# A change to a kernel

A Trainium2 kernel in Tile for eight cores. Each change is traced through the code before it is run; then its result is given, and at the end why.

## The reference

~~~python
import numpy as np
import jax
import jax.numpy as jnp
def _softmax(x, axis=-1):
    return jax.nn.softmax(x, axis=axis)
def _gelu(x):
    return jax.nn.gelu(x, approximate=True)
def _silu(x):
    return jax.nn.silu(x)
def _sigmoid(x):
    return jax.nn.sigmoid(x)
def _layernorm(x, axis=-1, eps=1e-05):
    m = jnp.mean(x, axis=axis, keepdims=True)
    v = jnp.var(x, axis=axis, keepdims=True)
    return (x - m) / jnp.sqrt(v + eps)
def _scatter_add(tgt, idx, src, axis=0):
    return tgt.at[idx].add(src)
def _segment_sum(src, seg, n):
    return jax.ops.segment_sum(src, seg, n)
kernel_name = 'mk_prb_d1_jaxref_r8_962966'
def setup_float32(seed: int=0):
    np.random.seed(seed)
    _w = jnp.asarray
    def _L0_attn_setup():
        import jax, jax.numpy as jnp
        import numpy as np
        import math
        D_MODEL, N_HEADS, D_K, D_C, D_HR = (128, 8, 128, 32, 32)
        B, S = (4, 256)
        key = jax.random.key(0)
        ks = jax.random.split(key, 17)
        def lin(k, fan_in, fan_out):
            lim = 1.0 / math.sqrt(fan_in)
            kw, kb = jax.random.split(k)
            W = jax.random.uniform(kw, (fan_in, fan_out), jnp.float32, -lim, lim)
            b = jax.random.uniform(kb, (fan_out,), jnp.float32, -lim, lim)
            return (W, b)
        W_DQ, b_DQ = lin(ks[0], D_MODEL, D_C)
        W_UQ, b_UQ = lin(ks[1], D_C, N_HEADS * D_K)
        W_DKV, b_DKV = lin(ks[2], D_MODEL, D_C)
        W_UK, b_UK = lin(ks[3], D_C, N_HEADS * D_K)
        W_UV, b_UV = lin(ks[4], D_C, N_HEADS * D_K)
        W_QR, b_QR = lin(ks[5], D_C, N_HEADS * D_HR)
        W_KR, b_KR = lin(ks[6], D_MODEL, D_HR)
        W_O, b_O = lin(ks[7], N_HEADS * D_K, D_MODEL)
        h_t = jax.random.normal(ks[8], (B, S, D_MODEL), jnp.float32)
        return {'h_t': h_t, 'W_DQ': W_DQ, 'b_DQ': b_DQ, 'W_UQ': W_UQ, 'b_UQ': b_UQ, 'W_DKV': W_DKV, 'b_DKV': b_DKV, 'W_UK': W_UK, 'b_UK': b_UK, 'W_UV': W_UV, 'b_UV': b_UV, 'W_QR': W_QR, 'b_QR': b_QR, 'W_KR': W_KR, 'b_KR': b_KR, 'W_O': W_O, 'b_O': b_O}
    _L0_attn_in = _L0_attn_setup()
    def _L0_ffn_setup():
        import jax, jax.numpy as jnp
        import numpy as np
        B, S, D, E, F, TOP_K = (4, 256, 128, 8, 512, 2)
        key = jax.random.key(0)
        k0, k1, k2, k3 = jax.random.split(key, 4)
        init = lambda k, shape, fan: (jax.random.normal(k, shape, jnp.float32) / np.sqrt(fan)).astype(jnp.float32)
        return {'x': jax.random.normal(k0, (B, S, D), jnp.float32), 'gate_w': init(k1, (D, E), D), 'w1': init(k2, (E, D, F), D), 'b1': jnp.zeros((E, F), jnp.float32), 'w2': init(k3, (E, F, D), F), 'b2': jnp.zeros((E, D), jnp.float32)}
    _L0_ffn_in = _L0_ffn_setup()
    _d = {'L0_attn_h_t': _L0_attn_in['h_t'], 'L0_attn_W_DQ': _L0_attn_in['W_DQ'], 'L0_attn_b_DQ': _L0_attn_in['b_DQ'], 'L0_attn_W_UQ': _L0_attn_in['W_UQ'], 'L0_attn_b_UQ': _L0_attn_in['b_UQ'], 'L0_attn_W_DKV': _L0_attn_in['W_DKV'], 'L0_attn_b_DKV': _L0_attn_in['b_DKV'], 'L0_attn_W_UK': _L0_attn_in['W_UK'], 'L0_attn_b_UK': _L0_attn_in['b_UK'], 'L0_attn_W_UV': _L0_attn_in['W_UV'], 'L0_attn_b_UV': _L0_attn_in['b_UV'], 'L0_attn_W_QR': _L0_attn_in['W_QR'], 'L0_attn_b_QR': _L0_attn_in['b_QR'], 'L0_attn_W_KR': _L0_attn_in['W_KR'], 'L0_attn_b_KR': _L0_attn_in['b_KR'], 'L0_attn_W_O': _L0_attn_in['W_O'], 'L0_attn_b_O': _L0_attn_in['b_O'], 'L0_ffn_gate_w': _L0_ffn_in['gate_w'], 'L0_ffn_w1': _L0_ffn_in['w1'], 'L0_ffn_b1': _L0_ffn_in['b1'], 'L0_ffn_w2': _L0_ffn_in['w2'], 'L0_ffn_b2': _L0_ffn_in['b2']}
    _x0 = _d['L0_attn_h_t']
    _d['L0_attn_h_t'] = jax.random.normal(jax.random.fold_in(jax.random.key(0), 1), (4, 1024, 128), dtype=_x0.dtype)
    del _x0
    return _d
def reference_float32(L0_attn_h_t, L0_attn_W_DQ, L0_attn_b_DQ, L0_attn_W_UQ, L0_attn_b_UQ, L0_attn_W_DKV, L0_attn_b_DKV, L0_attn_W_UK, L0_attn_b_UK, L0_attn_W_UV, L0_attn_b_UV, L0_attn_W_QR, L0_attn_b_QR, L0_attn_W_KR, L0_attn_b_KR, L0_attn_W_O, L0_attn_b_O, L0_ffn_gate_w, L0_ffn_w1, L0_ffn_b1, L0_ffn_w2, L0_ffn_b2):
    def _L0_attn_ref(h_t, W_DQ, b_DQ, W_UQ, b_UQ, W_DKV, b_DKV, W_UK, b_UK, W_UV, b_UV, W_QR, b_QR, W_KR, b_KR, W_O, b_O):
        import jax, jax.numpy as jnp
        import numpy as np
        import math
        D_MODEL, N_HEADS, D_K, D_C, D_HR = (128, 8, 128, 32, 32)
        B, S = (4, 256)
        b, s, _ = h_t.shape
        c_q = h_t @ W_DQ + b_DQ
        c_kv = h_t @ W_DKV + b_DKV
        q_c = (c_q @ W_UQ + b_UQ).reshape(b, s, N_HEADS, D_K).transpose(0, 2, 1, 3)
        k_c = (c_kv @ W_UK + b_UK).reshape(b, s, N_HEADS, D_K).transpose(0, 2, 1, 3)
        v_c = (c_kv @ W_UV + b_UV).reshape(b, s, N_HEADS, D_K).transpose(0, 2, 1, 3)
        q_r = (c_q @ W_QR + b_QR).reshape(b, s, N_HEADS, D_HR).transpose(0, 2, 1, 3)
        k_r = (h_t @ W_KR + b_KR)[:, None, :, :]
        k_r = jnp.broadcast_to(k_r, (b, N_HEADS, s, D_HR))
        q = jnp.concatenate([q_c, q_r], axis=-1)
        k = jnp.concatenate([k_c, k_r], axis=-1)
        scale = 1.0 / math.sqrt(D_K + D_HR)
        scores = jnp.einsum('bhsd,bhtd->bhst', q, k) * scale
        attn = jax.nn.softmax(scores, axis=-1)
        o = jnp.einsum('bhst,bhtd->bhsd', attn, v_c)
        o = o.transpose(0, 2, 1, 3).reshape(b, s, N_HEADS * D_K)
        return o @ W_O + b_O
    def _L0_ffn_ref(x, gate_w, w1, b1, w2, b2):
        import jax, jax.numpy as jnp
        import numpy as np
        B, S, D, E, F, TOP_K = (4, 256, 128, 8, 512, 2)
        b, s, d = x.shape
        e = gate_w.shape[1]
        xf = x.reshape(-1, d)
        t = xf.shape[0]
        logits = xf @ gate_w
        top_w, top_idx = jax.lax.top_k(logits, TOP_K)
        top_w = jax.nn.softmax(top_w.astype(jnp.float32), axis=-1).astype(x.dtype)
        combine = jnp.zeros((t, e), x.dtype).at[jnp.arange(t)[:, None], top_idx].add(top_w)
        h = jax.nn.gelu(jnp.einsum('td,edf->tef', xf, w1) + b1, approximate=False)
        y = jnp.einsum('tef,efd->ted', h, w2) + b2
        out = jnp.einsum('ted,te->td', y, combine)
        return out.reshape(b, s, d)
    x = L0_attn_h_t
    xn = _layernorm(x, axis=-1)
    x = x + _L0_attn_ref(xn, L0_attn_W_DQ, L0_attn_b_DQ, L0_attn_W_UQ, L0_attn_b_UQ, L0_attn_W_DKV, L0_attn_b_DKV, L0_attn_W_UK, L0_attn_b_UK, L0_attn_W_UV, L0_attn_b_UV, L0_attn_W_QR, L0_attn_b_QR, L0_attn_W_KR, L0_attn_b_KR, L0_attn_W_O, L0_attn_b_O) + _L0_ffn_ref(xn, L0_ffn_gate_w, L0_ffn_w1, L0_ffn_b1, L0_ffn_w2, L0_ffn_b2)
    return x
_drawn_inputs = setup_float32
def setup_float32(seed=0):
    import zlib
    import numpy as np
    out = dict(_drawn_inputs(seed))
    spreads = {'L0_ffn_b1': (0.0, 0.8), 'L0_ffn_b2': (0.0, 0.72)}
    factors = {'L0_attn_W_DQ': 8.0,
     'L0_attn_b_DQ': 8.0,
     'L0_attn_W_UQ': 8.0,
     'L0_attn_b_UQ': 8.0,
     'L0_attn_W_DKV': 8.0,
     'L0_attn_b_DKV': 4.722,
     'L0_attn_W_UK': 8.0,
     'L0_attn_b_UK': 64.0,
     'L0_attn_W_UV': 3.744,
     'L0_attn_W_QR': 8.0,
     'L0_attn_b_QR': 8.0,
     'L0_attn_W_KR': 8.0,
     'L0_attn_b_KR': 64.0,
     'L0_attn_b_O': 19.569,
     'L0_attn_b_UV': 6.191}
    for name, (base, spread) in spreads.items():
        noise = np.random.default_rng([zlib.crc32(name.encode()), seed]).standard_normal(out[name].shape)
        drawn = base * np.exp(spread * noise) if base else spread * noise
        out[name] = jnp.asarray(drawn.astype(out[name].dtype))
    for name, factor in factors.items():
        out[name] = (out[name] * factor).astype(out[name].dtype)
    return out
def setup_inputs():
    return {k: jnp.asarray(v).astype(jnp.bfloat16) for k, v in setup_float32(0).items()}
def reference(**inputs):
    out = reference_float32(**{k: v.astype(jnp.float32) for k, v in inputs.items()})
    return jax.tree.map(lambda v: v.astype(jnp.bfloat16), out)
~~~

## The kernel

This version passes the check below.

~~~python
import concourse.bass as bass
import concourse.tile as tile
from concourse import mybir
from concourse.masks import make_identity
F32 = mybir.dt.float32
BF = mybir.dt.bfloat16
FP16 = mybir.dt.float16
AF = mybir.ActivationFunctionType
ALU = mybir.AluOpType
AX = mybir.AxisListType
EN = mybir.EngineType
NH = 8
MSC = 64.0
BIG = 3.0e38
N1 = 12
S1_SLOTS = (3, 4, 5, 6, 7, 8, 9, 11, 13, 15)
def input_shard_spec():
    return {"L0_attn_h_t": (("core_a", "core_b"), None, None)}
def kernel(tc, ins, outs):
    nc = tc.nc
    with (
        tc.sbuf_pool(name="cst", bufs=1) as cst,
        tc.sbuf_pool(name="wrk", bufs=1) as wrk,
        tc.psum_pool(name="ps", bufs=1) as ps,
        tc.manual_schedule(engines={EN.PE, EN.Activation, EN.DVE, EN.Pool, EN.SP}),
    ):
        body(tc, nc, ins, outs[0], cst, wrk, ps)
def body(tc, nc, ins, out, cst, wrk, ps):
    x = ins["L0_attn_h_t"]
    W = {k[8:]: v for k, v in ins.items() if k.startswith("L0_attn_") and k != "L0_attn_h_t"}
    G = {k[7:]: v for k, v in ins.items() if k.startswith("L0_ffn_")}
    def row(v):
        return v[:].rearrange("(o n) -> o n", o=1)
    def big():
        return ps.tile([128, 2, 512], F32, name="big", tag="big", bufs=2)
    def sp(dt=F32):
        return ps.tile([128, 2, 512 if dt == F32 else 1024], dt, name="sp", tag="sp", bufs=2)
    nc.scalar.preload_act_table(AF.Sqrt)
    xa = cst.tile([128, 8, 128], BF, name="xa")
    uqk = cst.tile([65, 1024], BF, name="uqk")
    wk = cst.tile([128, 64], BF, name="wk")
    wqr = cst.tile([33, 256], BF, name="wqr")
    wdq = cst.tile([128, 128], BF, name="wdq")
    cqbb = cst.tile([128, 1], BF, name="cqbb")
    gw = cst.tile([128, 8], BF, name="gw")
    w1 = cst.tile([128, 8, 512], BF, name="w1")
    w2 = cst.tile([128, 8, 4, 128], BF, name="w2")
    b1r = cst.tile([8, 512], BF, name="b1r")
    b2c = cst.tile([33, 128], FP16, name="b2c")
    b2r = cst.tile([8, 128], BF, name="b2r")
    uv = cst.tile([32, 1024], BF, name="uv")
    wo = cst.tile([128, 8, 128], BF, name="wo")
    buvr = cst.tile([8, 128], BF, name="buvr")
    bdkv = cst.tile([128, 1], BF, name="bdkv")
    bo = cst.tile([1, 128], BF, name="bo")
    idb = cst.tile([128, 128], BF, name="idb")
    idh = cst.tile([128, 128], FP16, name="idh")
    idm = cst.tile([128, 128], BF, name="idm")
    nc.gpsimd.dma_start(out=wqr[0:32, :], in_=W["W_QR"][:, :])
    nc.gpsimd.dma_start(out=uqk[32:33, :], in_=row(W["b_UQ"]))
    make_identity(nc, idb[:])
    nc.gpsimd.memset(cqbb[:], 0.0)
    nc.gpsimd.memset(wdq[:], 0.0)
    nc.scalar.dma_start(out=uqk[0:32, :], in_=W["W_UQ"][:, :])
    nc.scalar.dma_start(out=uqk[33:65, :], in_=W["W_UK"][:, :])
    pid = nc.sync.partition_id()
    half = pid % 2
    xf = x[0]
    nc.sync.dma_start(out=xa[:, 0:4, :], in_=xf[bass.ds(half * 512, 512), :].rearrange("(p t) d -> p t d", p=128))
    nc.sync.dma_start(out=xa[:, 4:8, :], in_=xf[bass.ds((1 - half) * 512, 512), :].rearrange("(p t) d -> p t d", p=128))
    nc.sync.dma_start(out=wk[:, 0:32], in_=W["W_DKV"][:, :])
    nc.sync.dma_start(out=wk[:, 32:64], in_=W["W_KR"][:, :])
    nc.gpsimd.dma_start(out=wqr[32:33, :], in_=row(W["b_QR"]))
    nc.gpsimd.dma_start(out=b1r[:], in_=G["b1"][:, :])
    nc.gpsimd.dma_start(out=wdq[:, 0:32], in_=W["W_DQ"][:, :])
    for r in (0, 64):
        nc.gpsimd.dma_start(out=cqbb[r : r + 32, :], in_=W["b_DQ"][:].rearrange("(n o) -> n o", o=1))
    nc.gpsimd.dma_start(out=gw[:], in_=G["gate_w"][:, :])
    for e in (slice(0, 2), slice(2, 5), slice(5, 8)):
        nc.sync.dma_start(out=w1[:, e, :], in_=G["w1"][e].rearrange("e d f -> d e f"))
        nc.sync.dma_start(out=w2[:, e, :, :], in_=G["w2"][e].rearrange("e (p c) d -> p e c d", p=128))
    nc.sync.dma_start(out=uv[:], in_=W["W_UV"][:, :])
    nc.sync.dma_start(out=wo[:], in_=W["W_O"][:, :].rearrange("(h p) d -> p h d", p=128))
    nc.sync.dma_start(out=buvr[:], in_=W["b_UV"][:].rearrange("(h p) -> h p", p=128))
    nc.sync.dma_start(out=b2r[:], in_=G["b2"][:, :])
    nc.sync.dma_start(out=bo[:], in_=row(W["b_O"]))
    for r in range(4):
        nc.sync.dma_start(out=bdkv[32 * r : 32 * r + 32, :], in_=W["b_DKV"][:].rearrange("(n o) -> n o", o=1))
    gts = cst.tile([64, 8, 64], FP16, name="gts")
    nc.vector.memset(gts[:], 0.0)
    combh = cst.tile([128, 4, 33], FP16, name="combh")
    nc.vector.memset(combh[:], 0.0)
    nc.vector.memset(combh[:, :, 32:33], 1.0)
    nc.vector.memset(b2c[:], 0.0)
    nc.vector.tensor_copy(idh[:], idb[:])
    nc.vector.tensor_scalar(idm[:], idb[:], -1.0 / MSC, None, op0=ALU.mult)
    kb = cst.tile([128, 1], F32, name="kb")
    nc.vector.tensor_tensor(kb[:], idb[:, 33:34], idb[:, 97:98], op=ALU.add)
    nc.vector.tensor_scalar(kb[:], kb[:], MSC, None, op0=ALU.mult)
    cqb = cst.tile([128, 1], F32, name="cqb")
    nc.vector.tensor_tensor(cqb[:], idb[:, 32:33], idb[:, 96:97], op=ALU.add)
    mt = cst.tile([128, 16, 128], BF, name="mt")
    nc.vector.memset(mt[:, 0:4, :].rearrange("p a b -> p (a b)"), 0.0)
    cv = cst.tile([128, 8, 33], BF, name="cv")
    eps = cst.tile([128, 1], F32, name="eps")
    nc.vector.memset(eps[:], 1e-5)
    def warm(dst, n):
        for _ in range(n):
            nc.tensor.matmul(dst, lhsT=idb[:], rhs=idb[:], start=True, stop=True, skip_group_check=True)
    xn = cst.tile([128, 8, 128], FP16, name="xn")
    xnT = cst.tile([128, 1024], FP16, name="xnT")
    uqkT = cst.tile([128, 8, 66], BF, name="uqkT")
    wkT = cst.tile([64, 128], BF, name="wkT")
    hk = cst.tile([128, 512], FP16, name="hk")
    b1T = cst.tile([128, 4, 8], F32, name="b1T")
    st6 = cst.tile([128, 8, 6], F32, name="st6")
    mv = cst.tile([128, 8, 2], F32, name="mv")
    rs = cst.tile([128, 8], F32, name="rs")
    nb = cst.tile([128, 8], F32, name="nb")
    def stats(t):
        nc.vector.bn_stats(out=st6[:, t, :], in_=xa[:, t, :])
    def aggr(t):
        nc.vector.bn_aggr(out=mv[:, t, :], in_=st6[:, t, :])
    def std(g):
        q = slice(4 * g, 4 * g + 4)
        nc.scalar.activation(rs[:, q], mv[:, q, 1], AF.Sqrt, bias=eps[:, 0:1])
    def rstd(g):
        q = slice(4 * g, 4 * g + 4)
        nc.vector.reciprocal(rs[:, q], rs[:, q])
    def norm(t):
        nc.vector.tensor_scalar(xn[:, t, :], xa[:, t, :], mv[:, t, 0:1], rs[:, t : t + 1], op0=ALU.subtract, op1=ALU.mult)
    wm = sp()
    warm(wm[:, 0, 0:128], 12)
    pt = sp(BF)
    for h in range(NH):
        nc.tensor.transpose(pt[:, 0, 66 * h : 66 * h + 65], uqk[0:65, h * 128 : (h + 1) * 128], idb[0:65, 0:65])
    warm(wm[:, 0, 0:128], 6)
    ptv = pt[:, 0, 0:528].rearrange("p (h c) -> p h c", h=8)
    nc.scalar.copy(uqkT[:, :, 0:65], ptv[:, :, 0:65])
    for t in range(4):
        stats(t)
    for t in range(4):
        aggr(t)
    std(0)
    gt = big()
    gtv = gt[0:64, 0, 0:272].rearrange("p (h c) -> p h c", h=8)
    for h in range(NH):
        nc.tensor.matmul(gtv[0:32, h, 0:33], lhsT=uqkT[:, h, 33:65], rhs=uqkT[:, h, 0:33], start=True, stop=True, skip_group_check=True)
    for h in range(NH):
        nc.tensor.matmul(gtv[32:64, h, 0:33], lhsT=wqr[0:33, 32 * h : 32 * h + 32], rhs=idb[0:33, 0:33], start=True, stop=True, skip_group_check=True)
    nc.tensor.transpose(pt[0:64, 1, 0:128], wk[:], idb[:])
    nc.scalar.copy(gts[:, :, 0:33], gtv[:, :, 0:33])
    nc.scalar.copy(wkT[:], pt[0:64, 1, 0:128])
    for t in (4, 5):
        stats(t)
    rstd(0)
    stats(6)
    for t in range(4):
        norm(t)
    stats(7)
    for t in range(4, 8):
        aggr(t)
    px = sp(FP16)
    for t in range(2):
        nc.tensor.transpose(px[:, 0, t * 128 : (t + 1) * 128], xn[:, t, :], idh[:])
    nc.tensor.matmul(gt[:, 1, :], lhsT=wkT[:], rhs=gts[:].rearrange("p h c -> p (h c)"), start=True, stop=True)
    for t in range(2, 4):
        nc.tensor.transpose(px[:, 0, t * 128 : (t + 1) * 128], xn[:, t, :], idh[:])
    for c in range(4):
        nc.tensor.transpose(pt[:, 1, 256 + 8 * c : 264 + 8 * c], b1r[:, c:512:4], idb[0:8, 0:8])
    nc.vector.tensor_copy(xnT[:, 0:512], px[:, 0, 0:512])
    std(1)
    nc.scalar.preload_act_table(AF.Gelu)
    nc.scalar.copy(b1T[:].rearrange("p c e -> p (c e)"), pt[:, 1, 256:288])
    nc.scalar.mul(hk[:], gt[:, 1, :], 1.0 / float(160.0) ** 0.5)
    rstd(1)
    norm(4)
    norm(5)
    nc.gpsimd.tensor_copy(wdq[:, 64:96], wdq[:, 0:32])
    nc.gpsimd.tensor_tensor(cqb[:], cqb[:], cqbb[:], op=ALU.add)
    q = slice(6, 8)
    nc.gpsimd.tensor_tensor(nb[:, q], mv[:, q, 0], rs[:, q], op=ALU.mult)
    nc.gpsimd.tensor_scalar(nb[:, q], nb[:, q], -1.0, None, op0=ALU.mult)
    for t in (6, 7):
        nc.gpsimd.tensor_scalar(xn[:, t, :], xa[:, t, :], rs[:, t : t + 1], nb[:, t : t + 1], op0=ALU.mult, op1=ALU.add)
    cq = cst.tile([128, 512], FP16, name="cq")
    kp = cst.tile([128, 4, 1024], FP16, name="kp")
    units = [(st, p) for st in range(4) for p in range(4)]
    pms, qms, pts, ss, us, fin, hts = {}, {}, {}, {}, {}, {}, {}
    def keys_mm(p):
        pk = big()
        for g in range(2):
            nc.tensor.matmul(pk[:, g, :], lhsT=hk[:, p * 128 : (p + 1) * 128], rhs=xnT[:, g * 512 : (g + 1) * 512], start=True, stop=True)
        return pk
    def keys(p):
        pk = keys_mm(p)
        nc.scalar.activation(kp[:, p, :].rearrange("p (g t) -> p g t", g=2), pk[:], AF.Identity, bias=kb[:, 0:1])
    def s1_step(k):
        st, p = units[k // 2]
        g, u = k % 2, k // 2
        s = sp()
        for a in range(2):
            r = slice(64 * a, 64 * a + 64)
            nc.tensor.matmul(s[:, a, :], lhsT=cq[r, st * 128 : (st + 1) * 128], rhs=kp[r, p, g * 512 : (g + 1) * 512], start=True, stop=True)
        if k % 4 == 0:
            pms[u // 2] = wrk.tile([128, 2, 2, 2], F32, name="pm", tag="pm", bufs=4)
        pm = pms[u // 2]
        nc.vector.tensor_reduce(out=pm[:, u % 2, g, :], in_=s[:], axis=AX.X, op=ALU.max)
        if k % 4 == 3:
            nc.vector.tensor_tensor(mt[:, u - 1 : u + 1, 33:128:64], pm[:, :, 0, :], pm[:, :, 1, :], op=ALU.max)
    def caq(i, m):
        pq = m[:, 1, 0:256].rearrange("p (b s) -> p b s", b=2)
        for b in range(2):
            nc.tensor.matmul(pq[:, b, :], lhsT=mt[:, 2 * i + b, :], rhs=idm[:], start=True, stop=True, skip_group_check=True)
        st = i // 2
        qm = wrk.tile([128, 2, 128], FP16, name="qm", tag="qm", bufs=4)
        nc.vector.tensor_tensor(qm[:], pq, cq[:, st * 128 : (st + 1) * 128].unsqueeze(1).to_broadcast([128, 2, 128]), op=ALU.add)
        qms[2 * i], qms[2 * i + 1] = qm[:, 0, :], qm[:, 1, :]
    def up(h):
        e = h // 2
        ph = big()
        for b in range(2):
            c = 2 * (h % 2) + b
            nc.tensor.matmul(ph[:, b, :], lhsT=w1[:, e, c:512:4], rhs=xnT[:, 0:512], start=True, stop=True)
        for b in range(2):
            c = 2 * (h % 2) + b
            ht = wrk.tile([128, 512], BF, name="ht", tag="ht", bufs=14)
            nc.scalar.activation(ht[:], ph[:, b, :], AF.Gelu, bias=b1T[:, c, e : e + 1])
            hts[e, c] = ht
    lg = cst.tile([128, 4, 8], F32, name="lg")
    top = cst.tile([128, 4, 8], F32, name="top")
    sel = cst.tile([128, 4, 8], F32, name="sel")
    mid = cst.tile([128, 4], F32, name="mid")
    comb = cst.tile([128, 4, 8], F32, name="comb")
    combT = cst.tile([33, 512], FP16, name="combT")
    acc = cst.tile([128, 4, 128], F32, name="acc")
    pys = {}
    def down(h):
        e, q = h // 2, 2 * (h % 2)
        py = sp()
        for t in (0, 1):
            for c in range(4):
                nc.tensor.matmul(py[:, 0, 128 * t : 128 * t + 128], lhsT=hts[e, c][:, (q + t) * 128 : (q + t + 1) * 128], rhs=w2[:, e, c, :], start=(c == 0), stop=(c == 3), skip_group_check=True)
        yw = wrk.tile([128, 2, 128], F32, name="yw", tag="yw", bufs=3)
        nc.vector.tensor_tensor(yw[:], py[:, 0, 0:256].rearrange("p (t d) -> p t d", t=2), comb[:, q : q + 2, e].unsqueeze(2).to_broadcast([128, 2, 128]), op=ALU.mult)
        nc.gpsimd.tensor_tensor(acc[:, q : q + 2, :], acc[:, q : q + 2, :], yw[:], op=ALU.add)
    def gate_mm():
        pg = sp()[:, 0, 0:32].rearrange("p (t e) -> p t e", t=4)
        for t in range(4):
            nc.tensor.matmul(pg[:, t, :], lhsT=xnT[:, t * 128 : (t + 1) * 128], rhs=gw[:], start=True, stop=True, skip_group_check=True)
        nc.vector.tensor_copy(lg[:], pg)
    def router_a():
        for t in range(4):
            nc.vector.max(out=top[:, t, :], in_=lg[:, t, :])
        nc.vector.tensor_tensor(mid[:], top[:, :, 0], top[:, :, 1], op=ALU.add)
        nc.vector.memset(top[:, :, 2:8], BIG)
        nc.vector.tensor_scalar(mid[:], mid[:], 0.5, None, op0=ALU.mult)
        for t in range(4):
            nc.vector.match_replace(out=sel[:, t, :], in_to_replace=top[:, t, :], in_values=lg[:, t, :], imm_value=-BIG)
        nc.vector.tensor_tensor(comb[:], lg[:], mid[:].unsqueeze(2).to_broadcast([128, 4, 8]), op=ALU.subtract)
    def router_b():
        nc.scalar.activation(comb[:], comb[:], AF.Tanh)
        nc.gpsimd.tensor_scalar(sel[:], sel[:], -BIG, None, op0=ALU.is_equal)
        nc.gpsimd.tensor_scalar(comb[:], comb[:], 0.5, 0.5, op0=ALU.mult, op1=ALU.add)
        nc.gpsimd.tensor_tensor(comb[:], comb[:], sel[:], op=ALU.mult)
        nc.gpsimd.tensor_copy(combh[:, :, 0:8], comb[:])
    def router_T():
        pcT = sp(FP16)[0:33, 0, 0:512]
        for t in range(4):
            nc.tensor.transpose(pcT[:, t * 128 : (t + 1) * 128], combh[:, t, :], idh[:])
        nc.scalar.copy(combT[:], pcT)
    def values():
        pv = sp()[:, 0, 0:256].rearrange("p (t c) -> p t c", t=8)
        for t in range(8):
            nc.tensor.matmul(pv[:, t, :], lhsT=xnT[:, t * 128 : (t + 1) * 128], rhs=wk[:, 0:32], start=True, stop=True, skip_group_check=True)
        nc.scalar.copy(cv[:, :, 0:32], pv)
    u0 = big()
    q0 = sp()
    def gelu(ph, b, h):
        e, c = h // 2, 2 * (h % 2) + b
        ht = wrk.tile([128, 512], BF, name="ht", tag="ht", bufs=14)
        nc.scalar.activation(ht[:], ph[:, b, :], AF.Gelu, bias=b1T[:, c, e : e + 1])
        hts[e, c] = ht
    nc.tensor.matmul(u0[:, 0, :], lhsT=w1[:, 0, 0:512:4], rhs=xnT[:, 0:512], start=True, stop=True)
    gelu(u0, 0, 0)
    nc.tensor.matmul(q0[:, 0, :], lhsT=wdq[:], rhs=xnT[:, 0:512], start=True, stop=True)
    nc.tensor.matmul(q0[:, 1, :], lhsT=hk[:, 0:128], rhs=xnT[:, 0:512], start=True, stop=True)
    nc.vector.tensor_scalar(cq[:, 0:128], q0[:, 0, 0:128], cqb[:, 0:1], None, op0=ALU.add)
    nc.vector.tensor_scalar(kp[:, 0, 0:512], q0[:, 1, :], kb[:, 0:1], None, op0=ALU.add)
    nc.tensor.matmul(u0[:, 1, :], lhsT=w1[:, 0, 1:512:4], rhs=xnT[:, 0:512], start=True, stop=True)
    gelu(u0, 1, 0)
    px = sp(FP16)
    for t in range(4):
        nc.tensor.transpose(px[:, 0, t * 128 : (t + 1) * 128], xn[:, 4 + t, :], idh[:])
    nc.vector.tensor_copy(xnT[:, 512:1024], px[:, 0, 0:512])
    nc.vector.tensor_scalar(cq[:, 128:512], q0[:, 0, 128:512], cqb[:, 0:1], None, op0=ALU.add)
    k0 = big()
    nc.tensor.matmul(k0[:, 0, :], lhsT=hk[:, 0:128], rhs=xnT[:, 512:1024], start=True, stop=True)
    nc.scalar.activation(kp[:, 0, 512:1024], k0[:, 0, :], AF.Identity, bias=kb[:, 0:1])
    up(1)
    s1_step(0)
    nc.gpsimd.memset(cv[:], 1.0)
    nc.gpsimd.memset(mt[:, 4:16, :].rearrange("p a b -> p (a b)"), 0.0)
    nc.gpsimd.tensor_copy(acc[:], xa[:, 0:4, :])
    gate_mm()
    s1_step(1)
    keys(1)
    router_a()
    k = 2
    extra = {2: [router_b], 3: [lambda: keys(2)], 5: [lambda: keys(3)], 10: [router_T], 12: [values]}
    for h in range(2, 19):
        if h < 16:
            up(h)
        if h >= 3:
            down(h - 3)
        for f in extra.get(h, []):
            f()
        if k < N1 and h in S1_SLOTS:
            s1_step(k)
            k += 1
    uvT = cst.tile([128, 8, 32], BF, name="uvT")
    buvT = cst.tile([128, 8], BF, name="buvT")
    wvo = cst.tile([128, 2, 128], FP16, name="wvo")
    def outw1():
        pu = sp(BF)[:, 0, 0:288].rearrange("p (h c) -> p h c", h=9)
        for h in range(NH):
            nc.tensor.transpose(pu[:, h, :], uv[:, h * 128 : (h + 1) * 128], idb[0:32, 0:32])
        nc.tensor.transpose(pu[:, 8, 0:8], buvr[:], idb[0:8, 0:8])
        nc.vector.tensor_copy(uvT[:], pu[:, 0:8, :])
        nc.vector.tensor_copy(buvT[:], pu[:, 8, 0:8])
    def outw2():
        pvo = sp()[:, 0, 0:256].rearrange("p (j d) -> p j d", j=2)
        for h in range(NH):
            q = 32 * (h % 4)
            nc.tensor.matmul(pvo[q : q + 32, h // 4, :], lhsT=uvT[:, h, :], rhs=wo[:, h, :], start=True, stop=True, tile_position=(0, q), skip_group_check=True)
        nc.vector.tensor_copy(wvo[:], pvo)
    def outw3():
        pc = sp()[0:1, 0, 0:128]
        for h in range(NH):
            nc.tensor.matmul(pc, lhsT=buvT[:, h : h + 1], rhs=wo[:, h, :], start=(h == 0), stop=False)
        for j in range(2):
            nc.tensor.matmul(pc, lhsT=bdkv[:], rhs=wvo[:, j, :], start=False, stop=False)
        nc.tensor.matmul(pc, lhsT=idb[0:1, 0:1], rhs=bo[:], start=False, stop=True)
        nc.vector.tensor_copy(b2c[0:8, :], b2r[:])
        nc.vector.tensor_copy(b2c[32:33, :], pc)
    def s2_fill(j):
        u, g = j // 2, j % 2
        p = units[u][1]
        s = big()
        for t in range(4):
            for a in range(2):
                r = slice(64 * a, 64 * a + 64)
                k0 = (4 * g + t) * 128
                nc.tensor.matmul(s[:, a, t * 128 : (t + 1) * 128], lhsT=kp[r, p, k0 : k0 + 128], rhs=qms[u][r, :], start=True, stop=True, skip_group_check=True)
        ss[j] = s
    def expo(j):
        u, g = j // 2, j % 2
        if g == 0:
            pts[u] = wrk.tile([128, 2, 1024], BF, name="pT", tag="pT", bufs=4)
        nc.scalar.activation(pts[u][:, :, 512 * g : 512 * g + 512], ss[j][:], AF.Exp)
    un = {st: cst.tile([128, 8, 32], FP16, name=f"un{st}") for st in range(4)}
    def pv(u, m):
        st, p = units[u]
        po = m[:, 0, 0:66].rearrange("p (a c) -> p a c", a=2)
        for a in range(2):
            for t in range(8):
                nc.tensor.matmul(po[:, a, :], lhsT=pts[u][:, a, t * 128 : (t + 1) * 128], rhs=cv[:, t, :], start=(t == 0), stop=(t == 7), skip_group_check=True)
        ri = wrk.tile([128, 2], F32, name="ri", tag="ri", bufs=4)
        nc.vector.reciprocal(ri[:], po[:, :, 32])
        nc.vector.tensor_tensor(un[st][:, 2 * p : 2 * p + 2, :], po[:, :, 0:32], ri[:].unsqueeze(2).to_broadcast([128, 2, 32]), op=ALU.mult)
    ob = [cst.tile([128, 128], BF, name=f"ob{st}") for st in range(4)]
    every = [cst.tile([128, 8, 128], BF, name=f"ev{st}") for st in range(4)]
    of = out[:, :, :].rearrange("b s d -> (b s) d").rearrange("(r p t) d -> p r t d", r=8, p=128)
    def fin2(st):
        pT = sp(FP16)[:, 0, 0:256].rearrange("p (j s) -> p j s", j=2)
        for j in range(2):
            nc.tensor.transpose(pT[:, j, :], un[st][:, 4 * j : 4 * j + 4, :].rearrange("p h c -> p (h c)"), idh[:])
        uT = wrk.tile([128, 2, 128], FP16, name="uT", tag="uT", bufs=2)
        nc.vector.tensor_copy(uT[:], pT)
        fin[st] = uT
    def fin3(st, cc):
        uT = fin[st]
        pf = sp()[:, 0, 0:128]
        for j in range(2):
            nc.tensor.matmul(pf, lhsT=uT[:, j, :], rhs=wvo[:, j, :], start=(j == 0), stop=False)
        nc.tensor.matmul(pf, lhsT=combT[:, st * 128 : (st + 1) * 128], rhs=b2c[:], start=False, stop=True)
        nc.vector.tensor_tensor(ob[st][:], pf, acc[:, st, :], op=ALU.add)
        cc.remote_dma_broadcast_einops(every[st][:], ob[st][:], remote_sem=cc.sems[st], repeat="R p d -> S p R d")
    def store(st, cc):
        cc.wait_inc(cc.sems[st], 16, acquire=[every[st][:]])
        nc.sync.dma_start(out=of[:, :, st, :], in_=every[st][:])
    with tc.collective(replica_groups=[list(range(8))], shared_outs=[e[:] for e in every], sems=4) as cc:
        caq(0, sp())
        s2_fill(0)
        todo = {1: [outw1], 3: [outw2], 5: [outw3]}
        for st in range(3):
            todo.setdefault(8 * st + 11, []).append(lambda st=st: fin2(st))
            todo.setdefault(8 * st + 13, []).append(lambda st=st: fin3(st, cc))
        for j in range(32):
            u, g = j // 2, j % 2
            expo(j)
            if j + 1 < 32:
                s2_fill(j + 1)
            if k < 32 and j % 4 != 3:
                s1_step(k)
                k += 1
            if g == 0:
                m = sp() if u >= 1 else None
                if u >= 1:
                    pv(u - 1, m)
                if u % 2 == 1 and u < 15:
                    caq((u + 1) // 2, m)
            for f in todo.get(j, []):
                f()
        pv(15, sp())
        fin2(3)
        for st in range(3):
            store(st, cc)
        fin3(3, cc)
        store(3, cc)
~~~

## The check

Each version is built for the chip and then run in the instruction-level simulator with its race detector on. The run must end, and the outputs must be finite and agree with the reference within bounds. A version can fail by a data race, a semaphore race, a deadlock, NaN or inf, wrong values, a read of memory that it has not written, or a refusal by the build. The simulator fills memory that was never written with NaN and refuses most reads of bytes that still belong to an earlier tile. Tile gives a tile its slot at its first write; tiles of one tag take their slots in the order in which the code first writes them, while other ready work may be reordered; a deadlock over slots is found when the kernel is built.

## Change 1, to the kernel above

~~~diff
--- before.py
+++ after.py
@@ -12,8 +12,6 @@
 NH = 8
 MSC = 64.0
 BIG = 3.0e38
-N1 = 12
-S1_SLOTS = (3, 4, 5, 6, 7, 8, 9, 11, 13, 15)
 def input_shard_spec():
     return {"L0_attn_h_t": (("core_a", "core_b"), None, None)}
 def kernel(tc, ins, outs):
@@ -224,7 +222,7 @@
             nc.tensor.matmul(ph[:, b, :], lhsT=w1[:, e, c:512:4], rhs=xnT[:, 0:512], start=True, stop=True)
         for b in range(2):
             c = 2 * (h % 2) + b
-            ht = wrk.tile([128, 512], BF, name="ht", tag="ht", bufs=14)
+            ht = wrk.tile([128, 512], BF, name="ht", tag="ht", bufs=18)
             nc.scalar.activation(ht[:], ph[:, b, :], AF.Gelu, bias=b1T[:, c, e : e + 1])
             hts[e, c] = ht
     lg = cst.tile([128, 4, 8], F32, name="lg")
@@ -235,17 +233,16 @@
     combT = cst.tile([33, 512], FP16, name="combT")
     acc = cst.tile([128, 4, 128], F32, name="acc")
     pys = {}
-    def down(h):
-        e, q = h // 2, 2 * (h % 2)
-        py = sp()
-        for t in (0, 1):
+    def down(e, m):
+        for t in range(4):
             for c in range(4):
-                nc.tensor.matmul(py[:, 0, 128 * t : 128 * t + 128], lhsT=hts[e, c][:, (q + t) * 128 : (q + t + 1) * 128], rhs=w2[:, e, c, :], start=(c == 0), stop=(c == 3), skip_group_check=True)
-        yw = wrk.tile([128, 2, 128], F32, name="yw", tag="yw", bufs=3)
-        nc.vector.tensor_tensor(yw[:], py[:, 0, 0:256].rearrange("p (t d) -> p t d", t=2), comb[:, q : q + 2, e].unsqueeze(2).to_broadcast([128, 2, 128]), op=ALU.mult)
-        nc.gpsimd.tensor_tensor(acc[:, q : q + 2, :], acc[:, q : q + 2, :], yw[:], op=ALU.add)
-    def gate_mm():
-        pg = sp()[:, 0, 0:32].rearrange("p (t e) -> p t e", t=4)
+                nc.tensor.matmul(m[:, 0, 128 * t : 128 * t + 128], lhsT=hts[e, c][:, t * 128 : (t + 1) * 128], rhs=w2[:, e, c, :], start=(c == 0), stop=(c == 3), skip_group_check=True)
+    def down_comb(e, m):
+        yw = wrk.tile([128, 4, 128], F32, name="yw", tag="yw", bufs=3)
+        nc.vector.tensor_tensor(yw[:], m[:, 0, :].rearrange("p (t d) -> p t d", t=4), comb[:, :, e].unsqueeze(2).to_broadcast([128, 4, 128]), op=ALU.mult)
+        nc.gpsimd.tensor_tensor(acc[:], acc[:], yw[:], op=ALU.add)
+    def gate_mm(m):
+        pg = m[:, 0, 0:32].rearrange("p (t e) -> p t e", t=4)
         for t in range(4):
             nc.tensor.matmul(pg[:, t, :], lhsT=xnT[:, t * 128 : (t + 1) * 128], rhs=gw[:], start=True, stop=True, skip_group_check=True)
         nc.vector.tensor_copy(lg[:], pg)
@@ -264,13 +261,13 @@
         nc.gpsimd.tensor_scalar(comb[:], comb[:], 0.5, 0.5, op0=ALU.mult, op1=ALU.add)
         nc.gpsimd.tensor_tensor(comb[:], comb[:], sel[:], op=ALU.mult)
         nc.gpsimd.tensor_copy(combh[:, :, 0:8], comb[:])
-    def router_T():
-        pcT = sp(FP16)[0:33, 0, 0:512]
+    def router_T(m):
+        pcT = m[0:33, 1, :].bitcast(FP16)[:, 0:512]
         for t in range(4):
             nc.tensor.transpose(pcT[:, t * 128 : (t + 1) * 128], combh[:, t, :], idh[:])
         nc.scalar.copy(combT[:], pcT)
-    def values():
-        pv = sp()[:, 0, 0:256].rearrange("p (t c) -> p t c", t=8)
+    def values(m):
+        pv = m[:, 1, 0:256].rearrange("p (t c) -> p t c", t=8)
         for t in range(8):
             nc.tensor.matmul(pv[:, t, :], lhsT=xnT[:, t * 128 : (t + 1) * 128], rhs=wk[:, 0:32], start=True, stop=True, skip_group_check=True)
         nc.scalar.copy(cv[:, :, 0:32], pv)
@@ -278,7 +275,7 @@
     q0 = sp()
     def gelu(ph, b, h):
         e, c = h // 2, 2 * (h % 2) + b
-        ht = wrk.tile([128, 512], BF, name="ht", tag="ht", bufs=14)
+        ht = wrk.tile([128, 512], BF, name="ht", tag="ht", bufs=18)
         nc.scalar.activation(ht[:], ph[:, b, :], AF.Gelu, bias=b1T[:, c, e : e + 1])
         hts[e, c] = ht
     nc.tensor.matmul(u0[:, 0, :], lhsT=w1[:, 0, 0:512:4], rhs=xnT[:, 0:512], start=True, stop=True)
@@ -299,50 +296,55 @@
     nc.scalar.activation(kp[:, 0, 512:1024], k0[:, 0, :], AF.Identity, bias=kb[:, 0:1])
     up(1)
     s1_step(0)
-    nc.gpsimd.memset(cv[:], 1.0)
-    nc.gpsimd.memset(mt[:, 4:16, :].rearrange("p a b -> p (a b)"), 0.0)
-    nc.gpsimd.tensor_copy(acc[:], xa[:, 0:4, :])
-    gate_mm()
-    s1_step(1)
-    keys(1)
-    router_a()
-    k = 2
-    extra = {2: [router_b], 3: [lambda: keys(2)], 5: [lambda: keys(3)], 10: [router_T], 12: [values]}
-    for h in range(2, 19):
-        if h < 16:
-            up(h)
-        if h >= 3:
-            down(h - 3)
-        for f in extra.get(h, []):
-            f()
-        if k < N1 and h in S1_SLOTS:
-            s1_step(k)
-            k += 1
     uvT = cst.tile([128, 8, 32], BF, name="uvT")
     buvT = cst.tile([128, 8], BF, name="buvT")
     wvo = cst.tile([128, 2, 128], FP16, name="wvo")
-    def outw1():
-        pu = sp(BF)[:, 0, 0:288].rearrange("p (h c) -> p h c", h=9)
+    def outw1(m):
+        pu = m[:, 1, :].bitcast(BF)[:, 0:288].rearrange("p (h c) -> p h c", h=9)
         for h in range(NH):
             nc.tensor.transpose(pu[:, h, :], uv[:, h * 128 : (h + 1) * 128], idb[0:32, 0:32])
         nc.tensor.transpose(pu[:, 8, 0:8], buvr[:], idb[0:8, 0:8])
-        nc.vector.tensor_copy(uvT[:], pu[:, 0:8, :])
-        nc.vector.tensor_copy(buvT[:], pu[:, 8, 0:8])
-    def outw2():
-        pvo = sp()[:, 0, 0:256].rearrange("p (j d) -> p j d", j=2)
+        nc.scalar.copy(uvT[:], pu[:, 0:8, :])
+        nc.scalar.copy(buvT[:], pu[:, 8, 0:8])
+    def outw2(m):
+        pvo = m[:, 1, 0:256].rearrange("p (j d) -> p j d", j=2)
         for h in range(NH):
             q = 32 * (h % 4)
             nc.tensor.matmul(pvo[q : q + 32, h // 4, :], lhsT=uvT[:, h, :], rhs=wo[:, h, :], start=True, stop=True, tile_position=(0, q), skip_group_check=True)
-        nc.vector.tensor_copy(wvo[:], pvo)
-    def outw3():
-        pc = sp()[0:1, 0, 0:128]
+        nc.scalar.copy(wvo[:], pvo)
+    def outw3(m):
+        pc = m[0:1, 1, 0:128]
         for h in range(NH):
             nc.tensor.matmul(pc, lhsT=buvT[:, h : h + 1], rhs=wo[:, h, :], start=(h == 0), stop=False)
         for j in range(2):
             nc.tensor.matmul(pc, lhsT=bdkv[:], rhs=wvo[:, j, :], start=False, stop=False)
         nc.tensor.matmul(pc, lhsT=idb[0:1, 0:1], rhs=bo[:], start=False, stop=True)
-        nc.vector.tensor_copy(b2c[0:8, :], b2r[:])
-        nc.vector.tensor_copy(b2c[32:33, :], pc)
+        nc.gpsimd.tensor_copy(b2c[0:8, :], b2r[:])
+        nc.scalar.copy(b2c[32:33, :], pc)
+    nc.gpsimd.memset(cv[:], 1.0)
+    nc.gpsimd.memset(mt[:, 4:16, :].rearrange("p a b -> p (a b)"), 0.0)
+    nc.gpsimd.tensor_copy(acc[:], xa[:, 0:4, :])
+    m = sp()
+    gate_mm(m)
+    s1_step(1)
+    keys(1)
+    router_a()
+    extra = {2: router_T, 3: values, 4: outw1, 5: outw2, 6: outw3}
+    for e in range(1, 8):
+        if e == 1:
+            router_b()
+        else:
+            m = sp()
+            down(e - 2, m)
+            if e - 2 in extra:
+                extra[e - 2](m)
+            down_comb(e - 2, m)
+        s1_step(2 * e)
+        up(2 * e)
+        if e < 3:
+            keys(e + 1)
+        s1_step(2 * e + 1)
+        up(2 * e + 1)
     def s2_fill(j):
         u, g = j // 2, j % 2
         p = units[u][1]
@@ -371,16 +373,16 @@
     ob = [cst.tile([128, 128], BF, name=f"ob{st}") for st in range(4)]
     every = [cst.tile([128, 8, 128], BF, name=f"ev{st}") for st in range(4)]
     of = out[:, :, :].rearrange("b s d -> (b s) d").rearrange("(r p t) d -> p r t d", r=8, p=128)
-    def fin2(st):
-        pT = sp(FP16)[:, 0, 0:256].rearrange("p (j s) -> p j s", j=2)
+    def fin2(st, m):
+        pT = m[:, 1, 256:512].bitcast(FP16)[:, 0:256].rearrange("p (j s) -> p j s", j=2)
         for j in range(2):
             nc.tensor.transpose(pT[:, j, :], un[st][:, 4 * j : 4 * j + 4, :].rearrange("p h c -> p (h c)"), idh[:])
         uT = wrk.tile([128, 2, 128], FP16, name="uT", tag="uT", bufs=2)
         nc.vector.tensor_copy(uT[:], pT)
         fin[st] = uT
-    def fin3(st, cc):
+    def fin3(st, cc, m):
         uT = fin[st]
-        pf = sp()[:, 0, 0:128]
+        pf = m[:, 1, 256:384]
         for j in range(2):
             nc.tensor.matmul(pf, lhsT=uT[:, j, :], rhs=wvo[:, j, :], start=(j == 0), stop=False)
         nc.tensor.matmul(pf, lhsT=combT[:, st * 128 : (st + 1) * 128], rhs=b2c[:], start=False, stop=True)
@@ -390,31 +392,44 @@
         cc.wait_inc(cc.sems[st], 16, acquire=[every[st][:]])
         nc.sync.dma_start(out=of[:, :, st, :], in_=every[st][:])
     with tc.collective(replica_groups=[list(range(8))], shared_outs=[e[:] for e in every], sems=4) as cc:
-        caq(0, sp())
+        nc.scalar.preload_act_table(AF.Exp)
+        m = sp()
+        down(6, m)
+        outw3(m)
+        down_comb(6, m)
+        k = 16
+        m = sp()
+        caq(0, m)
         s2_fill(0)
-        todo = {1: [outw1], 3: [outw2], 5: [outw3]}
-        for st in range(3):
-            todo.setdefault(8 * st + 11, []).append(lambda st=st: fin2(st))
-            todo.setdefault(8 * st + 13, []).append(lambda st=st: fin3(st, cc))
+        s1_step(k)
+        s2_fill(1)
+        m = sp()
+        down(7, m)
+        down_comb(7, m)
+        s1_step(k + 1)
+        k += 2
         for j in range(32):
             u, g = j // 2, j % 2
             expo(j)
-            if j + 1 < 32:
+            if g == 1:
+                m = sp()
+                if u >= 1:
+                    pv(u - 1, m)
+                if u % 2 == 0 and u < 14:
+                    caq(u // 2 + 1, m)
+                if u % 4 == 2 and u > 2:
+                    fin2(u // 4 - 1, m)
+                if u % 4 == 3 and u > 3:
+                    fin3(u // 4 - 1, cc, m)
+            if j >= 1 and j + 1 < 32:
                 s2_fill(j + 1)
-            if k < 32 and j % 4 != 3:
+            if g == 0 and k < 32:
                 s1_step(k)
                 k += 1
-            if g == 0:
-                m = sp() if u >= 1 else None
-                if u >= 1:
-                    pv(u - 1, m)
-                if u % 2 == 1 and u < 15:
-                    caq((u + 1) // 2, m)
-            for f in todo.get(j, []):
-                f()
-        pv(15, sp())
-        fin2(3)
+        m = sp()
+        pv(15, m)
+        fin2(3, m)
         for st in range(3):
             store(st, cc)
-        fin3(3, cc)
+        fin3(3, cc, sp())
         store(3, cc)
~~~

### Trace

1. The hunks in order.
 - `N1` and `S1_SLOTS` go.
 - Tag `ht` goes from 14 to 18 slots.
 - `down(e, m)` fills all four query tiles in bank 0 of a passed `sp` tile. `down_comb` does the DVE multiply into `yw` [128,4,128] F32 and the Pool add into `acc`.
 - `gate_mm`, `router_T`, `values`, `outw1`, `outw2` and `outw3` take `m`. All but `gate_mm` use bank 1, some through `bitcast`, and the evacuations of `outw1` to `outw3` move from DVE to ScalarE, with the `b2r` copy on Pool.
 - The middle loop becomes `for e in range(1, 8)` with fixed `s1_step(2 * e)` and `s1_step(2 * e + 1)`.
 - `fin2` and `fin3` use bank 1, columns 256 and up.
 - The tail loop: `s2_fill` runs two ahead at first; `pv`/`caq`/`fin2`/`fin3` move to `g == 1`; `s1_step` runs only at `g == 0`.

2. Slots of `ht`. `up(2*e)` and `up(2*e+1)` write four tiles of expert e, and `down(e - 2, m)` reads expert e-2 first. At e=2 eight are live, then experts 1 and 2 after it, with expert 0's reads already issued; at most 12 need storage at once. 18 slots suffice. After e=7 experts 6 and 7 remain, read by `down(6, m)` and `down(7, m)`. The growth is 4 KiB plus 3 KiB for `yw`. The large tiles (`w1` 8, `w2` 8, `kp` 8, `pT` 16, `ht` 18, `every` 8 KiB) are far below 208 KiB.

3. PSUM space. `big` is two slots of two banks and `sp` the same, so all 8 banks, unchanged. Does a held `m` wedge the tag? In the middle loop `m` is written by `down`, read by `down_comb`, and only then comes `s1_step`'s `sp`. In the tail `caq(0, m)` finishes before `s1_step(16)`. Each `m` has its readers issued before a third `sp` tile is first written. No cycle appears.

4. Operands of the bank 1 pieces. `m[0:33, 1, :].bitcast(FP16)[:, 0:512]` is 1024 bytes of a 2048-byte bank. `outw1` uses 288 BF elements, 576 bytes. `fin2` starts at byte 1024 of the bank and takes 512 bytes; `fin3` takes columns 256 to 383. Can a `start` clear an open group? `down` groups are in bank 0 and close before the extra starts in bank 1; `pv` is in bank 0, and `caq` is in bank 1 with closed single matmuls. `fin3` runs at u%4==3, `caq` at even u, so they use different `m` tiles. The Trainium skill's zero region is one bank by quadrants, so nothing open is cleared.

5. Engines. ScalarE reads PSUM and writes SBUF in `nc.scalar.copy(uvT[:], ...)`, legal. `nc.gpsimd.tensor_copy(b2c[0:8, :], b2r[:])` touches SBUF only. `b2c` was zeroed by DVE earlier, so rows 8 to 31 are defined. `bdkv`, `wo` and `buvr` keep their loads.

6. Order of the extras. e=2 runs `down(0)`, e=7 runs `down(5)` with `outw2`; then `outw3(m)` is explicit beside `down(6)`. `router_b` at e=1 precedes the first `down_comb(0)`, which reads `comb`. `combT` comes at e=4, `wvo` at e=7, `b2c` before the tail. Every consumer, `fin3` first at u=7, comes later.

7. Keys. `s1_step(2)` at e=1 uses p=1, from `keys(1)` before the loop. `s1_step(4)` at e=2 uses p=2, from `keys(2)` at e=1. `s1_step(6)` at e=3 uses p=3, from `keys(3)` at e=2. Closed by `if e < 3: keys(e + 1)`.

8. Score tiles. `s2_fill(0)` and `s2_fill(1)` precede the loop and hold both `big` slots. j=0 does `expo(0)` and no fill; j=1 does `expo(1)`, `caq(1, m)` (u=0), then `s2_fill(2)`, which needs `qms[1]`, made by `caq(0)`. j=30 fills 31; j=31 fills nothing. Two slots are enough.

9. Is `mt` complete when `caq(i)` reads it? `caq(i)` reads `mt[:, 2 * i + b, :]`; these shift columns are written at `if k % 4 == 3` with u = k//2, so units 2i and 2i+1 are written at k = 4i+3. The loop starts with k=18, and `if g == 0 and k < 32` gives step k = 18 + j/2 at even j.
 - u=0, j=1: `caq(1)` needs k=7, done in the middle loop.
 - u=6, j=13: `caq(4)` needs 19, done at j=2.
 - u=8, j=17: `caq(5)` needs 23, done at j=10.
 - u=10, j=21: `caq(6)` needs 27, done at j=18.
 - u=12, j=25: `u // 2 + 1` = 7 and u < 14 holds, so `caq(7)` needs k=31. At j=24 the step is k=30; k=31 comes at j=26.
 So `caq(7)` is traced before the write of `mt[:, 14:16, 33:128:64]`.

10. Cross-check against the earlier schedule: from k=12, steps at j%4 != 3, the twentieth step (k=31) falls at j=25, and `caq(7)` ran at u=13, j=26. There the order held by one iteration; here it is reversed by one.

11. What does `caq(7)` read? `nc.gpsimd.memset(mt[:, 4:16, :]...)` wrote zeros, so the read is of written bytes. Tile tracks the later DVE write as a write after read, so it is ordered and no race arises. For units 14 and 15 the term with `idm` (-1/64) is zero, so `qm` lacks the negative maximum that the `kb` row of 64 would multiply.

12. Does a missing shift matter? Softmax is shift-invariant unless exp overflows. With normalised x, `W_DQ` uniform to 8/sqrt(128)=0.71 gives c_q spread near 4.6; `W_UQ` to 1.41 gives q near 21. Keys are of the same size plus a bias to 11. Over 128 dimensions divided by sqrt(160), scores spread by hundreds. exp overflows fp32 and bf16 past about 88. Row maxima over 1024 keys exceed that almost everywhere, so `pT` holds inf.

13. Then `po` is inf in numerators and the denominator column. `reciprocal` gives 0 and inf times 0 is NaN in `un[3]` for heads 4 to 7; `cv` of both signs also gives inf minus inf. `fin3(3, ...)` carries it to the output.

14. Remaining: `fin2` at u=6, 10, 14 follows `pv(3)`, `pv(7)`, `pv(11)` at u=4, 8, 12, and `store` is unchanged.

15. Weighing: the slots, banks and operands close. The late `s1_step(31)` is certain on every schedule, since program order defines the dependency. The forecast is overflow of the unshifted exponential for the last two units, met as inf and then NaN rather than finite wrong values.

Verdict before the run: it produces NaN or inf (chance of passing: 4 in 100).

### Result

The version produced NaN or inf.

~~~text
concourse.bass_interp.WorkerFailure: Worker process crashed during simulation: 1 (exit code 1), 2 (exit code 1), 3 (exit code 1), 4 (exit code 1), 5 (exit code 1), 6 (exit code 1), 7 (exit code 1), 8 (exit code 1)
Worker 1 raised bass_rust.NonfiniteError: dt.float32@big_1436_set:[[1024, 128], [1, 1024]]_acted has 53572 nonfinite elements, 40.8721923828125%
(The other workers' errors are in this exception's `raised`, and on stderr.)
~~~

## Trying a fix

Step 9 found it: `caq(7)` at j=25 precedes `s1_step(31)` at j=26. Units 14 and 15 lack their shift, so `Exp` likely overflows their 1024-column `big` score tile, giving 53572 nonfinite elements. One more step before the loop puts step 31 at j=24.

~~~diff
--- before.py
+++ after.py
@@ -408,5 +408,6 @@
         down_comb(7, m)
         s1_step(k + 1)
-        k += 2
+        s1_step(k + 2)
+        k += 3
         for j in range(32):
             u, g = j // 2, j % 2
~~~

The loop now starts at k=19, so the step at even j is 19 + j/2. `caq(4)` to `caq(7)` need 19, 23, 27 and 31, which come before the loop and at j=8, 16 and 24. The added step writes one `sp` tile after `down_comb(7, m)` has read its own, and no tile grows. The remaining risk is a fault in the last units or stores that the overflow hid, which looks small. Chance of passing: 91 in 100.

The patched version passed the check.

The pass bears out the late step as the fault, and the patch cures it: `caq(7)` now reads a finished shift. The patched version was not run on a chip. It moves one `sp` round ahead of the first `expo`. The forecast's "before the loop" is false for step 19: the prologue ends with step 18, and step 19 falls at j=0. Moving `caq` to odd u, still ahead of `s2_fill(j + 1)`, is another place, untried.

## Why change 1 failed

Program order fixes which value a read returns: when the read is traced before the write, Tile orders the write after it, and the read gets what the `memset` left. This follows from the settled order of the code. Before the change, steps ran at three of every four j and `caq` stood at odd u, so the last batch was written one iteration ahead of its reader.

On a chip the same unshifted scores would enter exp, so the output would be damaged too.

The trace in hindsight. The forecast was right. Step 9 decided it: "k=30; k=31 comes at j=26", against `caq(7)` at j=25, and both counts hold. Step 10's earlier schedule, j=25 against j=26, recounts correctly, as does step 11's zero `idm` term.

Step 12's score size is an estimate, though the share of nonfinite values fits scores spread that widely. Step 13's NaN in `un[3]` was not reached, since the simulator stopped at an activation's result. The result settles that slots, banks and operands passed the build, and the patched version's pass shows no second fault behind the overflow.

To carry over. When a change re-spaces a producer that advances by its own counter, recompute at which trip each batch, down to the last, is written and compare it with its consumer's trip and its place inside the iteration. Where Tile orders the write after the read, a buffer pre-filled with zeros hides a late write from every check except those on the values, which here met them as nonfinite.
